# Reordered tail of the mixer: last unit's finish, low parts and out-projection split per batch, with new PSUM bank assignments

A Trainium2 kernel in raw Bass, reviewed for correctness before it was run.

## The reference

~~~python
import numpy as np
import jax
import jax.numpy as jnp
def _softmax(x, axis=-1):
    return jax.nn.softmax(x, axis=axis)
def _gelu(x):
    return jax.nn.gelu(x, approximate=True)
def _silu(x):
    return jax.nn.silu(x)
def _sigmoid(x):
    return jax.nn.sigmoid(x)
def _layernorm(x, axis=-1, eps=1e-05):
    m = jnp.mean(x, axis=axis, keepdims=True)
    v = jnp.var(x, axis=axis, keepdims=True)
    return (x - m) / jnp.sqrt(v + eps)
def _scatter_add(tgt, idx, src, axis=0):
    return tgt.at[idx].add(src)
def _segment_sum(src, seg, n):
    return jax.ops.segment_sum(src, seg, n)
kernel_name = 'mk_seq_preln_d1_jaxref_r8_edafed'
def setup_inputs(seed: int=0):
    np.random.seed(seed)
    _w = jnp.asarray
    def _L0_attn_setup():
        import jax, jax.numpy as jnp
        import numpy as np
        B, S, HID = (2, 256, 512)
        H, P, N, G, K = (128, 64, 128, 8, 4)
        INTER = H * P
        CONV_DIM = INTER + 2 * G * N
        CHUNK = 128
        EPS = 1e-05
        DT_MIN, DT_MAX = (0.0, 100.0)
        def _segsum(a):
            c = a.shape[-1]
            s = jnp.cumsum(a, axis=-1)
            diff = s[..., :, None] - s[..., None, :]
            mask = jnp.tril(jnp.ones((c, c), dtype=bool))
            return jnp.where(mask, diff, -jnp.inf)
        key = jax.random.key(seed)
        ks = jax.random.split(key, 4)
        proj = INTER + CONV_DIM + H
        return {'x': jax.random.normal(ks[0], (B, S, HID), jnp.float32), 'in_proj_w': jax.random.normal(ks[1], (proj, HID), jnp.float32) * 0.02, 'conv_w': jax.random.normal(ks[2], (CONV_DIM, 1, K), jnp.float32) * 0.2, 'conv_b': jnp.zeros((CONV_DIM,), jnp.float32), 'dt_bias': jnp.ones((H,), jnp.float32), 'A_log': jnp.log(jnp.arange(1, H + 1, dtype=jnp.float32)), 'D': jnp.ones((H,), jnp.float32), 'norm_w': jnp.ones((INTER,), jnp.float32), 'out_proj_w': jax.random.normal(ks[3], (HID, INTER), jnp.float32) * 0.02}
    _L0_attn_in = _L0_attn_setup()
    def _L0_ffn_setup():
        import jax, jax.numpy as jnp
        import numpy as np
        B_SZ, S, D_IN, D_OUT = (4, 512, 512, 512)
        E, R = (16, 16)
        key = jax.random.key(seed)
        ks = jax.random.split(key, 6)
        x = jax.random.normal(ks[0], (B_SZ, S, D_IN), dtype=jnp.float32)
        W = jax.random.normal(ks[1], (D_OUT, D_IN), dtype=jnp.float32) * (1.0 / np.sqrt(D_IN))
        b = jax.random.normal(ks[2], (D_OUT,), dtype=jnp.float32) * 0.01
        A = jax.random.normal(ks[3], (E, R, D_IN), dtype=jnp.float32) * (1.0 / np.sqrt(D_IN))
        Bw = jax.random.normal(ks[4], (E, D_OUT, R), dtype=jnp.float32) * (1.0 / np.sqrt(R))
        probs = jax.random.uniform(ks[5], (E,), dtype=jnp.float32)
        probs = probs / jnp.sum(probs)
        return {'x': x, 'W': W, 'b': b, 'A': A, 'B': Bw, 'probs': probs}
    _L0_ffn_in = _L0_ffn_setup()
    _d = {'L0_attn_x': _L0_attn_in['x'], 'L0_attn_in_proj_w': _L0_attn_in['in_proj_w'], 'L0_attn_conv_w': _L0_attn_in['conv_w'], 'L0_attn_conv_b': _L0_attn_in['conv_b'], 'L0_attn_dt_bias': _L0_attn_in['dt_bias'], 'L0_attn_A_log': _L0_attn_in['A_log'], 'L0_attn_D': _L0_attn_in['D'], 'L0_attn_norm_w': _L0_attn_in['norm_w'], 'L0_attn_out_proj_w': _L0_attn_in['out_proj_w'], 'L0_ffn_W': _L0_ffn_in['W'], 'L0_ffn_b': _L0_ffn_in['b'], 'L0_ffn_A': _L0_ffn_in['A'], 'L0_ffn_B': _L0_ffn_in['B'], 'L0_ffn_probs': _L0_ffn_in['probs']}
    _x0 = _d['L0_attn_x']
    _d['L0_attn_x'] = jax.random.normal(jax.random.fold_in(jax.random.key(seed), 1), (2, 512, 512), dtype=_x0.dtype)
    del _x0
    return _d
def reference(L0_attn_x, L0_attn_in_proj_w, L0_attn_conv_w, L0_attn_conv_b, L0_attn_dt_bias, L0_attn_A_log, L0_attn_D, L0_attn_norm_w, L0_attn_out_proj_w, L0_ffn_W, L0_ffn_b, L0_ffn_A, L0_ffn_B, L0_ffn_probs):
    def _L0_attn_ref(x, in_proj_w, conv_w, conv_b, dt_bias, A_log, D, norm_w, out_proj_w):
        import jax, jax.numpy as jnp
        import numpy as np
        B, S, HID = (2, 256, 512)
        H, P, N, G, K = (128, 64, 128, 8, 4)
        INTER = H * P
        CONV_DIM = INTER + 2 * G * N
        CHUNK = 128
        EPS = 1e-05
        DT_MIN, DT_MAX = (0.0, 100.0)
        def _segsum(a):
            c = a.shape[-1]
            s = jnp.cumsum(a, axis=-1)
            diff = s[..., :, None] - s[..., None, :]
            mask = jnp.tril(jnp.ones((c, c), dtype=bool))
            return jnp.where(mask, diff, -jnp.inf)
        b, s, _ = x.shape
        proj = jnp.einsum('bsd,ed->bse', x, in_proj_w)
        gate = proj[..., :INTER]
        hBC = proj[..., INTER:INTER + CONV_DIM]
        dt = proj[..., INTER + CONV_DIM:]
        xc = jnp.transpose(hBC, (0, 2, 1))
        xc = jax.lax.conv_general_dilated(xc, conv_w, (1,), [(K - 1, 0)], dimension_numbers=('NCH', 'OIH', 'NCH'), feature_group_count=CONV_DIM)
        xc = xc + conv_b[None, :, None]
        hBC = jax.nn.silu(jnp.transpose(xc, (0, 2, 1)))
        hs = hBC[..., :INTER].reshape(b, s, H, P)
        Bm = hBC[..., INTER:INTER + G * N].reshape(b, s, G, N)
        Cm = hBC[..., INTER + G * N:].reshape(b, s, G, N)
        A = -jnp.exp(A_log)
        dt = jnp.clip(jax.nn.softplus(dt + dt_bias), DT_MIN, DT_MAX)
        rep = H // G
        Bh = jnp.repeat(Bm, rep, axis=2)
        Ch = jnp.repeat(Cm, rep, axis=2)
        nc = s // CHUNK
        xch = (hs * dt[..., None]).reshape(b, nc, CHUNK, H, P)
        Bc = Bh.reshape(b, nc, CHUNK, H, N)
        Cc = Ch.reshape(b, nc, CHUNK, H, N)
        A_dt = (dt * A).reshape(b, nc, CHUNK, H).transpose(0, 3, 1, 2)
        A_cum = jnp.cumsum(A_dt, axis=-1)
        L = jnp.exp(_segsum(A_dt))
        Y_diag = jnp.einsum('bzlhn,bzshn,bhzls,bzshp->bzlhp', Cc, Bc, L, xch)
        decay_states = jnp.exp(A_cum[..., -1:] - A_cum)
        states = jnp.einsum('bzlhn,bhzl,bzlhp->bzhpn', Bc, decay_states, xch)
        states_p = jnp.concatenate([jnp.zeros_like(states[:, :1]), states], axis=1)
        A_last = jnp.pad(A_cum[..., -1], ((0, 0), (0, 0), (1, 0)))
        decay_chunk = jnp.exp(_segsum(A_last))
        new_states = jnp.einsum('bhzc,bchpn->bzhpn', decay_chunk, states_p)
        prev = new_states[:, :-1]
        Y_off = jnp.einsum('bzlhn,bzhpn,bhzl->bzlhp', Cc, prev, jnp.exp(A_cum))
        Y = (Y_diag + Y_off).reshape(b, s, H, P) + hs * D[None, None, :, None]
        y = Y.reshape(b, s, INTER)
        g = y * jax.nn.silu(gate)
        gg = g.reshape(b, s, G, INTER // G)
        var = jnp.mean(gg * gg, axis=-1, keepdims=True)
        gg = gg * jax.lax.rsqrt(var + EPS)
        out = gg.reshape(b, s, INTER) * norm_w
        return jnp.einsum('bsi,oi->bso', out, out_proj_w)
    def _L0_ffn_ref(x, W, b, A, B, probs):
        import jax, jax.numpy as jnp
        import numpy as np
        B_SZ, S, D_IN, D_OUT = (4, 512, 512, 512)
        E, R = (16, 16)
        out = jnp.einsum('bsd,od->bso', x, W) + b
        h = jnp.einsum('bsd,erd->bser', x, A)
        contrib = jnp.einsum('bser,e,eor->bso', h, probs, B)
        return out + contrib
    x = L0_attn_x
    x = x + _L0_attn_ref(_layernorm(x, axis=-1), L0_attn_in_proj_w, L0_attn_conv_w, L0_attn_conv_b, L0_attn_dt_bias, L0_attn_A_log, L0_attn_D, L0_attn_norm_w, L0_attn_out_proj_w)
    x = x + _L0_ffn_ref(_layernorm(x, axis=-1), L0_ffn_W, L0_ffn_b, L0_ffn_A, L0_ffn_B, L0_ffn_probs)
    return x
_drawn_inputs = setup_inputs
def setup_inputs(seed=0):
    import zlib
    import numpy as np
    out = dict(_drawn_inputs(seed))
    spreads = {'L0_attn_conv_b': (0.0, 0.1),
     'L0_attn_dt_bias': (1.0, 0.6),
     'L0_attn_D': (1.0, 0.2),
     'L0_attn_norm_w': (1.0, 0.2)}
    factors = {'L0_attn_A_log': 8.0, 'L0_ffn_b': 8.0}
    for name, (base, spread) in spreads.items():
        noise = np.random.default_rng([zlib.crc32(name.encode()), seed]).standard_normal(out[name].shape)
        drawn = base * np.exp(spread * noise) if base else spread * noise
        out[name] = jnp.asarray(drawn.astype(out[name].dtype))
    for name, factor in factors.items():
        out[name] = (out[name] * factor).astype(out[name].dtype)
    return out
~~~

## The kernel before

This version passed the check below.

Parts that the change does not touch are left out, as marked.

~~~python
from contextlib import ExitStack
import numpy as np
import concourse.bass as bass
from concourse import mybir
F32 = mybir.dt.float32
F32R = mybir.dt.float32r
ALU = mybir.AluOpType
ACT = mybir.ActivationFunctionType
BATCH, SEQ, HID = 2, 512, 512
HEADS, HEAD_DIM, STATE, GROUPS, TAPS = 128, 64, 128, 8, 4
INTER = HEADS * HEAD_DIM
P = 128
CHUNKS = SEQ // P
LATER = CHUNKS - 1
KT = HID // P
UNITS = INTER // GROUPS // P
PAIR = P // HEAD_DIM
GH = HEADS // GROUPS
HALF = UNITS // 2
ALL = GROUPS * UNITS
GROUP_TILES = 2 + 2 * UNITS
NEXT_B, NEXT_C = 12, 15
TILES = 2 + GROUPS * GROUP_TILES - 2
NORM_EPS = 1e-5
DT_MAX = 100.0
RAW, SPLIT, RING = 3, 3, 4
PRELOADED = RAW + SPLIT
TABLE_STORES = 16 * 2
DMA_SCRATCH = 8192
# ... lines 30 to 55 left out
def build(nc, x, w_in, w_dt, conv_bc, unit_cols, dt_bias, a_log, w_out, w_dense, lora_a, lora_b, probs,
          bias, out):
    scratch = lambda name, shape: nc.dram_tensor(name, shape, F32, kind="Internal").ap()
# ... lines 59 to 65 left out
    with ExitStack() as ctx:
        sb = lambda name, shape, dt=F32: ctx.enter_context(nc.sbuf_tensor(name, shape, dt))
        psum = lambda name, shape: ctx.enter_context(nc.psum_tensor(name, shape, F32))
# ... lines 69 to 80 left out
        sem = lambda name: ctx.enter_context(nc.semaphore(name))
# ... lines 82 to 93 left out
def prologue(nc, banks, x_high, x_low, mixed, ident, causal, eps_col, buffers, loads, counts, x_tokens, w_dt,
# ... lines 95 to 102 left out
    TB = BATCH * CHUNKS
    ER = lora_a.shape[0] // P
    TURNS = 4
    with ExitStack() as ctx:
        sb = lambda name, shape, dt=F32: ctx.enter_context(nc.sbuf_tensor(name, shape, dt))
        sem = lambda name: ctx.enter_context(nc.semaphore(name))
# ... lines 109 to 275 left out
        def _(s):
# ... lines 277 to 293 left out
            def inverse_of(b):
                s.wait_ge(log_ready, b + 1)
                s.activation(inverse[:, b], logged[:, b], ACT.Exp, scale=-1.0).then_inc(inverse_ready, 1)
            s.wait_ge(ident_ready, 5)
            s.activation(warm[:], eps_col[:], ACT.Sqrt)
            for tb in range(TB + 2):
# ... lines 300 to 303 left out
                if tb == 4:
                    s.wait_ge(small_in, 48)
                    s.activation(wdt_high[:], wdt[:], ACT.Copy).then_inc(wdt_ready, 1)
            s.activation(a_neg[:], alog[:], ACT.Exp).then_inc(a_exp_ready, 1)
            for t in range(SPLIT):
                s.wait_ge(raw_in[t], 16)
                s.activation(w_high[:, t], raw[:, t], ACT.Copy).then_inc(w_high_ready, 1)
            exp_of(0)
            exp_of(1)
# ... lines 313 to 320 left out
            def high_part(t):
                s.wait_ge(raw_in[t % RAW], 32)
                s.wait_ge(projected, BATCH * (t + 1 - SPLIT))
                s.activation(w_high[:, t % SPLIT], raw[:, t % RAW], ACT.Copy).then_inc(w_high_ready, 1)
            def table_of(i):
                b, kind = i // 3, i % 3
                s.wait_ge(table_turned, i + 1)
                s.activation(table[:, b, :, kind].rearrange("p g (h c) -> p c g h", c=CHUNKS),
                             bank[4 + i % 2].rearrange("p (c g h) -> p c g h", c=CHUNKS, g=2 * GROUPS),
                             ACT.Copy).then_inc(table_ready, 1)
            def growth(b):
                s.wait_ge(sums_ready, b + 1)
# ... lines 333 to 338 left out
                s.wait_ge(grown_ready, b + 1)
                s.activation(chunk_decay[:, b], grown[:, b, P - 1::P], ACT.Copy).then_inc(chunk_ready, 1)
            s.wait_ge(tap_bc_in, 16)
            bc_tap0(0, head_bank[:])
            high_part(3)
            s.wait_ge(lora_in, 48)
            for r in range(ER):
                s.activation(lb[:, r], lb[:, r], ACT.Copy, scale=pr[:, r:r + 1]).then_inc(lora_ready, 1)
            bc_tap0(1, g_bank[:])
            high_part(4)
# ... lines 349 to 357 left out
            for k in range(KT):
                s.wait_ge(lora_product, k + 1)
                s.activation(dense[:, k], head_bank[:, k % 2], ACT.Copy).then_inc(lora_out, 1)
        @block.vector
        def _(v):
# ... lines 363 to 371 left out
            def normed(tb):
# ... lines 373 to 376 left out
                v.tensor_scalar(xn[:, tb % 2], xt[:, tb], moments[:, tb, 0:1], rstd[:, tb:tb + 1],
                                ALU.subtract, ALU.mult).then_inc(xn_ready, 1)
            def low_of(tb):
                b, c = tb // CHUNKS, tb % CHUNKS
                at = slice(c * P, (c + 1) * P)
                v.wait_ge(high_ready, tb + 1)
                v.tensor_tensor(x_low[:, b, :, at], bank[tb % TURNS][:].rearrange("p (k t) -> p k t", k=KT),
                                x_high[:, b, :, at].bitcast(F32), ALU.subtract).then_inc(low_ready, 1)
            def z_of(b):
                v.wait_ge(dt_product, b + 1)
                v.tensor_scalar(z[:, b], bank[4 + b][:], dtb[:, 0:1], None, ALU.add).then_inc(z_ready, 1)
            def one_plus_of(b):
                v.wait_ge(exp_ready, b + 1)
                v.tensor_scalar(one_plus[:, b], small[:, b], 1.0, None, ALU.add).then_inc(one_ready, 1)
            def lost_of(b):
                v.wait_ge(one_ready, b + 1)
                v.scalar_tensor_tensor(out=lost[:, b], in0=one_plus[:, b], scalar=1.0, in1=small[:, b],
                                       op0=ALU.subtract, op1=ALU.subtract).then_inc(lost_ready, 1)
            def ratio_of(b):
                v.wait_ge(lost_ready, b + 1)
                v.wait_ge(inverse_ready, b + 1)
                v.tensor_tensor(lost[:, b], lost[:, b], inverse[:, b], ALU.mult).then_inc(ratio_ready, 1)
            def log1p_of(b):
                v.wait_ge(ratio_ready, b + 1)
                v.wait_ge(log_ready, b + 1)
                v.tensor_tensor(logged[:, b], logged[:, b], lost[:, b], ALU.subtract).then_inc(log1p_ready, 1)
            def softplus_of(b):
                v.wait_ge(z_ready, b + 1)
                v.wait_ge(log1p_ready, b + 1)
                v.scalar_tensor_tensor(out=dt[:, b], in0=z[:, b], scalar=0.0, in1=logged[:, b], op0=ALU.max,
                                       op1=ALU.add).then_inc(softplus_ready, 1)
            def clipped(b):
                v.wait_ge(softplus_ready, b + 1)
                v.tensor_scalar(dt[:, b], dt[:, b], DT_MAX, 0.0, ALU.min, ALU.max).then_inc(dt_ready, 1)
            def dta_of(b):
                v.wait_ge(dt_ready, b + 1)
                v.tensor_scalar(dta[:, b], dt[:, b], a_neg[:, 0:1], None, ALU.mult).then_inc(dta_ready, 1)
            def sums_of(b):
                v.wait_ge(dta_ready, b + 1)
# ... lines 416 to 420 left out
            def bc_tap(i, t, src):
# ... lines 422 to 425 left out
                v.scalar_tensor_tensor(out=bc_conv[:, t, :, i:], in0=src[:, :, 0:SEQ - i],
                                       scalar=tap_bc[:, t, TAPS - 1 - i:TAPS - i], in1=bc_conv[:, t, :, i:],
                                       op0=ALU.mult, op1=ALU.add)\
                 .then_inc(bc_tap_chain if i < TAPS - 1 else bc_conv_ready, 1)
            def tap(i):
                if i == 1:
# ... lines 432 to 434 left out
                v.scalar_tensor_tensor(out=hs[:, 0, :, i:], in0=x_bank[:, :, 0:SEQ - i],
                                       scalar=cols[:, 0, TAPS - 1 - i:TAPS - i], in1=hs[:, 0, :, i:],
                                       op0=ALU.mult, op1=ALU.add).then_inc(tap_chain if i < TAPS - 1 else conv_ready, 1)
            for tb in range(TB + 3):
                if tb < TB:
# ... lines 440 to 448 left out
                if tb == 5:
                    v.wait_ge(wdt_ready, 1)
                    v.tensor_tensor(wdt_low[:], wdt[:], wdt_high[:].bitcast(F32), ALU.subtract).then_inc(wdt_ready, 1)
            v.wait_ge(a_exp_ready, 1)
            v.tensor_scalar(a_neg[:], a_neg[:], -1.0, None, ALU.mult).then_inc(a_ready, 1)
            z_of(0)
            z_of(1)
# ... lines 456 to 475 left out
                bc_tap(i, 1, g_bank)
            for i in range(1, TAPS):
                tap(i)
            v.wait_ge(causal_ready, 1)
def mixer(nc, banks, x_high, x_low, mixed, ident, causal, eps_col, buffers, loads, counts, w_in, conv_bc,
          unit_cols, w_out, bias, dense_dram, sums_dram, grown_dram, table_dram, chunk_dram, out_tokens):
    x_bank, g_bank, d_bank, heads = banks
    out_bank = [x_bank[:, 0], x_bank[:, 1], d_bank[:, 0], d_bank[:, 1]]
    head_bank = [heads[:, 0], heads[:, 1]]
    raw, w_high, w_low, tap_bc, cols, bc_conv, hs, scores, grown_rows = buffers
    raw_in, tap_bc_in, cols_in, (sums_stored, grown_stored, tables_stored), dense_stored, sums_in, grown_in = loads
    (w_high_ready, w_low_ready, projected, bc_tap0_ready, bc_tap_chain, bc_conv_ready, tap0_ready, tap_chain,
     conv_ready) = counts
    TB = BATCH * CHUNKS
    DT, SUMS, DECAY = range(3)
    with ExitStack() as ctx:
        sb = lambda name, shape, dt=F32: ctx.enter_context(nc.sbuf_tensor(name, shape, dt))
        sem = lambda name: ctx.enter_context(nc.semaphore(name))
        out_high, out_low = sb("out_high", [P, RING, HID], F32R), sb("out_low", [P, RING, HID], F32R)
# ... lines 495 to 519 left out
        (bc_silu, b_turned, b_tok_ready, bc_product, bc_ready, c_ready, squares_turned, var_done, std_ready, rstd_ready, out_done,
         added, mixed_ready) = (
            sem(n) for n in ("bc_silu", "b_turned", "b_tok_ready", "bc_product", "bc_ready", "c_ready", "squares_turned", "var_done",
                             "std_ready", "rstd_ready", "out_done", "added", "mixed_ready"))
        dense, dense_high, dense_low = x_high[:, 0].bitcast(F32), x_low[:, 0], x_high[:, 0]
        bias_row = bc_conv[:, 0, 0]
        xn = hs[:, 0]
        xt_high, xt_low = w_high, w_low
        xn_bank = [g_bank[:, 0], g_bank[:, 1]]
        product_bank = [heads[:, 0], heads[:, 1], x_bank[:, 0], x_bank[:, 1]]
        stats, moments = sb("stats2", [P, TB, 6]), sb("moments2", [P, TB, 2])
        std, rstd = sb("std2", [P, TB]), sb("rstd2", [P, TB])
        (dense_in, bias_in, mean_ready, ln_std_ready, ln_rstd_ready, xn_ready, xt_turned, xt_high_ready, xt_ready,
         product, biased, ready, stored) = (
            sem(n) for n in ("dense_in", "bias_in", "mean_ready", "ln_std_ready", "ln_rstd_ready", "xn_ready2",
                             "xt_turned", "xt_high_ready", "xt_ready",
                             "product", "biased", "result_ready", "stored2"))
        stats_link, dense_high_ready, dense_low_ready = (
            sem(n) for n in ("stats_link", "dense_high_ready", "dense_low_ready"))
        block = ctx.enter_context(nc.Block())
        def table_of(kind, b, q):
            return tables[:, b, q // HALF, kind, PAIR * (q % HALF):PAIR * (q % HALF + 1)]
        @block.sync
        def _(sp):
            def load_weight(g, at):
                n, slot = tile_number(g, at), (2 + at) % RAW
                sp.wait_ge(w_low_ready, n + 1 - RAW)
                sp.dma_start(raw[:, slot].rearrange("p k f -> p (k f)"), w_in[n]).then_inc(raw_in[slot], 16)
            def load_out(k, s):
                reached(sp, out_low_ready, k - 1)
                sp.dma_start(out_raw[:, s], w_out[k]).then_inc(out_raw_in[s], 16)
            def load_sums(k, s, b):
                reached(sp, diag_done, BATCH * (k - 2) + b + 1)
                sp.dma_start(scores[:, s, b].rearrange("p r c l -> p (r c l)"),
                             sums_dram[b * ALL + k].partition_broadcast(P)).then_inc(sums_in[s][b], 16)
            def load_grown(k, b):
                reached(sp, y_sum, BATCH * (k - 1) + b + 1)
# ... lines 557 to 626 left out
        def _(pe):
            def project(g, at, b, to):
                n, slot = tile_number(g, at), (2 + at) % SPLIT
                if b == 0:
# ... lines 631 to 642 left out
            def diagonal(k, s, b):
                if k == 0:
                    pe.wait_ge(b_tok_ready, 1)
                pe.wait_ge(scores_ready, BATCH * k + b + 1)
                pe.wait_ge(xdt_ready, BATCH * k + b + 1)
                for c in range(CHUNKS):
# ... lines 649 to 658 left out
            def turn_hs(k, s, b):
# ... lines 660 to 663 left out
                mm.then_inc(turned, 1)
            def bc_of(b, to):
                for c in range(CHUNKS):
                    at = slice(c * P, (c + 1) * P)
                    mm = pe.matmul(to[:, b, at], bc_conv[:, 0, b, at], bc_conv[:, 1, b, at], start=True, stop=True)
                mm.then_inc(bc_product, 1)
            def turn_b(b, to):
                for c in range(LATER):
                    mm = pe.transpose(to[:, b, c * P:(c + 1) * P], bc_conv[:, 0, b, c * P:(c + 1) * P], ident[:])
                mm.then_inc(b_turned, 1)
            def turn_squares():
                for tb in range(TB):
                    b, at = tb // CHUNKS, slice(tb % CHUNKS * P, (tb % CHUNKS + 1) * P)
                    mm = pe.transpose(g_bank[:, b, at], square_sum[:, b, at], ident[:])
                mm.then_inc(squares_turned, 1)
            def out_part(j, c, i):
                b, q, at = j % 2, flushed(j)[i], slice(c * P, (c + 1) * P)
                pe.matmul(out_bank[c], y_high[:, q, b, at], out_high[:, q], start=(i == 0), stop=False)
                pe.matmul(out_bank[c], y_high[:, q, b, at], out_low[:, q], start=False, stop=False)
                return pe.matmul(out_bank[c], y_low[:, q, b, at], out_high[:, q], start=False, stop=(i == 1))
            def out_product(j, c):
                out_part(j, c, 0)
                out_part(j, c, 1).then_inc(out_done, 1)
            def turn_xn(tb):
                pe.wait_ge(xn_ready, tb + 1)
                if tb >= 2:
                    pe.wait_ge(xt_ready, tb - 1)
                for k in range(KT):
                    mm = pe.transpose(xn_bank[tb % 2][:, k * P:(k + 1) * P], xn[:, tb % 2, k * P:(k + 1) * P],
                                      ident[:])
                mm.then_inc(xt_turned, 1)
            def product_of(tb):
                to = product_bank[tb % len(product_bank)]
                pe.wait_ge(xt_ready, tb + 1)
                if tb == 0:
                    pe.wait_ge(dense_low_ready, KT)
                if tb in (2, 3):
                    pe.wait_ge(added, emptied(ALL + 1, tb - 2))
                if tb >= len(product_bank):
                    pe.wait_ge(ready, tb + 1 - len(product_bank))
                for k in range(KT):
                    high, low = xt_high[:, tb % SPLIT, k], xt_low[:, tb % SPLIT, k]
# ... lines 706 to 713 left out
            def body(g, last):
                for j in range(UNITS):
# ... lines 716 to 721 left out
                    if ahead:
                        pe.wait_ge(conv_ready, k + 1)
                        for b in range(BATCH):
                            reached(pe, added, emptied(k - 1, b))
# ... lines 726 to 742 left out
                            reached(pe, var_done, g)
                        if j in (5, 6) and not last:
                            pe.wait_ge(bc_conv_ready, 2 * (g + 1) + j - 4)
                        if turn_over:
                            pe.wait_ge(bc_ready, g + 2)
                        for b in range(BATCH):
                            project(ahead[0], x_at + 1, b, g_bank[:, b])
                    if j == 0:
                        pe.wait_ge(c_ready, g + 1)
                    for b in range(BATCH):
                        carry(k, b)
                    if k > 1:
                        pe.wait_ge(y_low_ready, k - j % 2)
                        pe.wait_ge(out_low_ready, k - j % 2)
                        for c in (0, 1):
                            if ahead:
                                pe.wait_ge(conv_ready, k + 2)
                            else:
                                pe.wait_ge(added, emptied(k - 1, c))
                            out_product(j, c)
                    if j in (4, 5) and not last:
                        pe.wait_ge(gate_ready, BATCH * (k + 2))
                        for b in range(BATCH):
                            project(g, (NEXT_B, NEXT_C)[j - 4], b, g_bank[:, b])
                    if ahead:
                        for b in range(BATCH):
                            turn_hs(k + 1, (j + 1) % 2, b)
                    if j == 0 and g > 0:
                        pe.wait_ge(square_added, (UNITS - 1) * g)
                        pe.wait_ge(gate_ready, BATCH * (k + 2))
# ... lines 773 to 784 left out
                project(0, 1, b, g_bank[:, b])
            pe.wait_ge(bc_silu, 1)
            turn_b(0, heads)
            turn_b(1, heads)
            pe.wait_ge(bc_silu, 2)
            for b in range(BATCH):
                bc_of(b, d_bank)
            over_groups(pe, body)
            later_outs(UNITS - 1, ALL - 1)
            pe.wait_ge(out_low_ready, ALL)
            for c in range(CHUNKS):
                pe.wait_ge(added, emptied(ALL - 1, c))
                out_part(UNITS, c, 0)
            pe.wait_ge(y_low_ready, ALL)
            for c in range(CHUNKS):
                out_part(UNITS, c, 1).then_inc(out_done, 1)
            pe.wait_ge(square_added, (UNITS - 1) * GROUPS)
            turn_squares()
            for c in range(CHUNKS):
                pe.wait_ge(added, emptied(ALL, c))
                out_product(UNITS + 1, c)
            turn_xn(0)
            turn_xn(1)
            product_of(0)
            for tb in range(2, TB):
                turn_xn(tb)
                product_of(tb - 1)
            product_of(TB - 1)
        @block.scalar
        def _(s):
            def high_part(g, at):
                n, slot = tile_number(g, at), (2 + at) % SPLIT
                s.wait_ge(raw_in[slot], 16 * (n // RAW + 1) if isinstance(n, int) else
                          16 * (GROUP_TILES // RAW * g + (2 + at) // RAW + 1))
                reached(s, projected, BATCH * (n + 1 - SPLIT))
                s.activation(w_high[:, slot], raw[:, slot], ACT.Copy).then_inc(w_high_ready, 1)
            def differences(k, g, q, b):
                if q % HALF == 0:
# ... lines 823 to 830 left out
            def decays(k, q, b):
                s.wait_ge(relu_ready, BATCH * k + b + 1)
                s.activation(scores[:, q % 2, b], scores[:, q % 2, b], ACT.Exp, scale=-1.0).then_inc(exp_ready, 1)
            def tap0(g, q, k):
                if q % HALF == 0:
# ... lines 836 to 845 left out
            def silu_hs(k, i):
                s.wait_ge(conv_ready, k + 1)
                s.activation(hs[:, i], hs[:, i], ACT.Silu).then_inc(hs_ready, 1)
            def silu_bc(g, t):
                s.wait_ge(bc_conv_ready, 2 * g + t + 1)
                s.activation(bc_conv[:, t], bc_conv[:, t], ACT.Silu).then_inc(bc_silu, 1)
            def silu_gate(g, q, k, b):
                s.wait_ge(projected, BATCH * tile_number(g, place(g, q) + 1) + b + 1)
                s.activation(gate[:, q % 2, b], g_bank[:, b], ACT.Silu).then_inc(gate_ready, 1)
            def keep_b(g, turned_b):
                s.wait_ge(b_turned, BATCH * (g + 1))
# ... lines 857 to 859 left out
            def keep_c(g):
                s.wait_ge(bc_silu, 2 * g + 2)
                reached(s, carried, BATCH * UNITS * g)
                s.activation(c_feat[:], bc_conv[:, 1], ACT.Copy).then_inc(c_ready, 1)
            def finish(g, q, k):
                s.wait_ge(y_ready, BATCH * (k + 1))
                reached(s, out_done, CHUNKS * (k - 2))
                s.activation(y_high[:, q % RING], y[:], ACT.Copy, scale=norm_col[:, q:q + 1]).then_inc(y_high_ready, 1)
                if q == 0:
                    reached(s, squares_turned, g)
                    s.activation(square_sum[:], y[:], ACT.Square).then_inc(squared, 1)
                else:
                    s.activation(gate[:, q % 2], y[:], ACT.Square).then_inc(squared, 1)
            def group_std(done):
                s.wait_ge(var_done, done)
                reached(s, rstd_ready, done - 1)
                s.activation(g_std[:], squares[:], ACT.Sqrt, bias=eps_col[:], scale=1.0 / (INTER // GROUPS))\
                 .then_inc(std_ready, 1)
            def norm_std(pair):
                s.wait_ge(mean_ready, pair + 1)
                at = slice(2 * pair, 2 * pair + 2)
                s.activation(std[:, at], moments[:, at, 1], ACT.Sqrt, bias=eps_col[:]).then_inc(ln_std_ready, 1)
            def body(g, last):
                for j in range(UNITS + 1 if last else UNITS):
                    k = UNITS * g + j
                    prev, now, ahead = (unit(g, last, j + i) for i in range(-1, 2))
                    splits = splits_of(g, last, j) if now else []
                    if now and j == 0:
                        if g > 0:
                            keep_b(g, g_bank)
                        keep_c(g)
                    if j in (5, 6) and not last:
                        bc_tap0(g, j - 5)
                    if prev:
                        finish(*prev)
                    if now:
                        s.wait_ge(out_raw_in[j % 2], 16 * (HALF * g + j // 2 + 1))
                        reached(s, out_done, CHUNKS * (k - 2))
                        s.activation(out_high[:, j % RING], out_raw[:, j % 2], ACT.Copy).then_inc(out_high_ready, 1)
                    if j == 1 and g > 0:
                        group_std(g)
                    if ahead:
                        tap0(*ahead)
# ... lines 903 to 920 left out
                    if last and j == UNITS - 1:
                        s.wait_ge(dense_in, 16)
                        for i in range(KT):
                            s.activation(dense_high[:, i], dense[:, i], ACT.Copy).then_inc(dense_high_ready, 1)
            silu_bc(0, 0)
            silu_bc(0, 1)
# ... lines 927 to 950 left out
        def _(v):
            def tap(i, g, q, k):
# ... lines 953 to 956 left out
                v.scalar_tensor_tensor(out=hs[:, q % 2, :, i:], in0=x_bank[:, :, 0:SEQ - i],
                                       scalar=cols[:, q, TAPS - 1 - i:TAPS - i], in1=hs[:, q % 2, :, i:],
                                       op0=ALU.mult, op1=ALU.add).then_inc(tap_chain if i < TAPS - 1 else conv_ready, 1)
            def bc_tap(i, m, t):
                if i == 1:
# ... lines 962 to 964 left out
                v.scalar_tensor_tensor(out=bc_conv[:, t, :, i:], in0=g_bank[:, :, 0:SEQ - i],
                                       scalar=tap_bc[:, t, TAPS - 1 - i:TAPS - i], in1=bc_conv[:, t, :, i:],
                                       op0=ALU.mult, op1=ALU.add)\
                 .then_inc(bc_tap_chain if i < TAPS - 1 else bc_conv_ready, 1)
            def y_low_part(q, k):
                v.wait_ge(y_high_ready, k + 1)
                v.scalar_tensor_tensor(out=y_low[:, q % RING], in0=y[:], scalar=norm_col[:, q:q + 1],
                                       in1=y_high[:, q % RING].bitcast(F32), op0=ALU.mult, op1=ALU.subtract)\
                 .then_inc(y_low_ready, 1)
            def score(g, q, k, b):
                if q == 0:
                    v.wait_ge(bc_ready, g + 1)
                v.wait_ge(exp_ready, BATCH * k + b + 1)
                at = scores[:, q % 2, b].rearrange("p r c l -> p r (c l)")
                v.tensor_tensor(at, at, bc[:, b].rearrange("p c l -> p (c l)").unsqueeze(1)
                                .to_broadcast([P, PAIR, SEQ]), ALU.mult).then_inc(scores_ready, 1)
            def carried_state(g, q, k, b):
                u = BATCH * k + b
                if q % HALF == 0:
                    v.wait_ge(chunk_in[b][q // HALF], 16 * (g + 1))
                v.wait_ge(states_added, u + 1)
                reached(v, carried, u - 1)
                v.tensor_copy(state[:, b, 0].rearrange("p r d -> p (r d)"), head_bank[b][:, 0:P]).then_inc(state_link, 1)
                for c in range(1, LATER):
                    v.wait_ge(state_link, u * (LATER - 1) + c)
                    for r in range(PAIR):
                        at = c * P + r * HEAD_DIM
                        op = v.scalar_tensor_tensor(
                            out=state[:, b, c, r], in0=state[:, b, c - 1, r],
                            scalar=chunk_tab[:, b, PAIR * q + r, c:c + 1], in1=head_bank[b][:, at:at + HEAD_DIM],
                            op0=ALU.mult, op1=ALU.add)
                    op.then_inc(state_link if c < LATER - 1 else state_ready, 1)
            def carry_part(k, b):
                u = BATCH * k + b
                v.wait_ge(carried, u + 1)
                v.wait_ge(grown_in[b], 32 * (k + 1))
                rows = grown[:, b].rearrange("p c l -> p (c l)")
                v.tensor_tensor(rows, head_bank[b][:, 0:LATER * P], rows, ALU.mult).then_inc(carry_scaled, 1)
            def skip(q, k):
                v.wait_ge(diag_done, BATCH * (k + 1))
                reached(v, squared, k)
                v.scalar_tensor_tensor(out=y[:], in0=hs[:, q % 2], scalar=d_col[:, q:q + 1], in1=d_bank[:],
                                       op0=ALU.mult, op1=ALU.add).then_inc(skip_added, 1)
            def add_carry(k, b):
                u = BATCH * k + b
                v.wait_ge(carry_scaled, u + 1)
                v.wait_ge(skip_added, k + 1)
                v.tensor_tensor(y[:, b, P:], y[:, b, P:], grown[:, b].rearrange("p c l -> p (c l)"), ALU.add)\
# ... lines 1013 to 1023 left out
            def keep_bc(g, src):
                v.wait_ge(bc_product, BATCH * (g + 1))
                reached(v, scores_ready, BATCH * UNITS * g)
                v.tensor_tensor(bc[:].rearrange("p b c l -> p (b c) l"),
                                src[:].rearrange("p b (c l) -> p (b c) l", c=CHUNKS),
                                causal[:].unsqueeze(1).to_broadcast([P, TB, P]), ALU.mult).then_inc(bc_ready, 1)
            def add_outs(g, j, cs):
                k, b = UNITS * g + j, j % 2
                for c in cs:
                    to = acc[:, CHUNKS * b + c]
                    v.wait_ge(out_done, CHUNKS * (k - 2) + c + 1)
                    if j % UNITS in (2, 3):
                        v.tensor_copy(to, out_bank[c]).then_inc(added, 1)
                    else:
                        v.wait_ge(added, emptied(k - 2, c))
                        v.tensor_tensor(to, out_bank[c], to, ALU.add).then_inc(added, 1)
            def normed_out(done, at):
                v.wait_ge(added, emptied(UNITS * done + at // CHUNKS, at % CHUNKS))
                v.scalar_tensor_tensor(out=mixed[:, at], in0=acc[:, at], scalar=g_rstd[:, at:at + 1],
                                       in1=mixed[:, at], op0=ALU.mult, op1=ALU.add).then_inc(mixed_ready, 1)
            def squares_of(done):
                v.wait_ge(squares_turned, done)
                reached(v, std_ready, done - 1)
                v.tensor_reduce(squares[:], g_bank[:].rearrange("p b (c l) -> p (b c) l", c=CHUNKS),
                                mybir.AxisListType.X, ALU.add).then_inc(var_done, 1)
            def group_rstd(done):
                v.wait_ge(std_ready, done)
# ... lines 1051 to 1053 left out
            def norm_stats(pair):
                v.wait_ge(mixed_ready, TB * (GROUPS - 1) + 2 * (pair + 1))
                for tb in (2 * pair, 2 * pair + 1):
                    op = v.bn_stats(stats[:, tb], mixed[:, tb])
                op.then_inc(stats_link, 1)
            def norm_moments(pair):
                v.wait_ge(stats_link, pair + 1)
                for tb in (2 * pair, 2 * pair + 1):
                    op = v.bn_aggr(moments[:, tb], stats[:, tb])
# ... lines 1063 to 1067 left out
            def normed(tb):
# ... lines 1069 to 1072 left out
                v.tensor_scalar(xn[:, tb % 2], mixed[:, tb], moments[:, tb, 0:1], rstd[:, tb:tb + 1],
                                ALU.subtract, ALU.mult).then_inc(xn_ready, 1)
            def low_of(tb):
                v.wait_ge(xt_high_ready, tb + 1)
# ... lines 1077 to 1079 left out
            def result(tb):
                v.wait_ge(product, tb + 1)
                v.wait_ge(biased, tb + 1)
                v.tensor_tensor(mixed[:, tb], product_bank[tb % len(product_bank)], mixed[:, tb], ALU.add).then_inc(ready, 1)
            def body(g, last):
                for j in range(UNITS):
# ... lines 1086 to 1096 left out
                    scores_here = last or j not in (5, 6)
                    if scores_here:
                        score(g, j, k, 0)
                    if k > 2:
                        add_outs(g, j - 1, (3,))
                    if scores_here:
                        score(g, j, k, 1)
                    if j == UNITS - 1 and not last:
                        keep_bc(g + 1, g_bank)
                    if prev:
                        y_low_part(prev[1], prev[2])
                    if j == 1 and g > 0:
                        group_rstd(g)
                    if g > 0:
                        for at in {1: (0, 1), 2: (2, 3, 4), 3: (5, 6, 7)}.get(j, ()):
                            normed_out(g, at)
                    if ahead:
                        tap(1, *ahead)
                    for b in range(BATCH):
                        carried_state(*now, b)
                    if ahead:
                        tap(2, *ahead)
                        tap(3, *ahead)
                    skip(j, k)
                    for b in range(BATCH):
                        carry_part(k, b)
                    for b in range(BATCH):
                        add_carry(k, b)
                    if k > 1:
                        add_outs(g, j, (0, 1))
                    if j in (4, 5) and not last:
                        for b in range(BATCH):
                            score(*ahead, b)
            keep_bc(0, d_bank)
            over_groups(v, body)
            y_low_part(UNITS - 1, ALL - 1)
            add_outs(GROUPS - 1, UNITS - 1, (2, 3))
            add_outs(GROUPS - 1, UNITS, range(CHUNKS))
            squares_of(GROUPS)
            group_rstd(GROUPS)
            def summed(pair):
                for tb in (2 * pair, 2 * pair + 1):
                    normed_out(GROUPS, tb)
            summed(0)
            norm_stats(0)
            norm_moments(0)
            summed(1)
# ... lines 1144 to 1180 left out
        def _(pool):
# ... lines 1182 to 1186 left out
            def add_squares(g, q, k):
                pool.wait_ge(squared, k + 1)
                if q == 0:
                    return
                reached(pool, square_added, (UNITS - 1) * g + q - 1)
                pool.tensor_tensor(square_sum[:], square_sum[:], gate[:, q % 2], ALU.add).then_inc(square_added, 1)
            def gated(q, k, b):
                u = BATCH * k + b
                pool.wait_ge(y_sum, u + 1)
                pool.wait_ge(gate_ready, u + 1)
                pool.tensor_tensor(y[:, b], y[:, b], gate[:, q % 2, b], ALU.mult).then_inc(y_ready, 1)
            def decayed(q, k, b):
                u = BATCH * k + b
# ... lines 1200 to 1203 left out
                                   col.unsqueeze(3).to_broadcast([P, LATER, PAIR, HEAD_DIM]), ALU.mult)\
                    .then_inc(xdecay_ready, 1)
            def body(g, last):
                for j in range(UNITS):
                    k = UNITS * g + j
                    prev = unit(g, last, j - 1)
                    splits = splits_of(g, last, j)
                    for b in range(BATCH):
                        decayed(j, k, b)
                    for at in splits[:1]:
                        low_part(*at)
                    if prev:
                        add_squares(*prev)
                    pool.wait_ge(out_high_ready, k + 1)
                    pool.tensor_tensor(out_low[:, j % RING], out_raw[:, j % 2], out_high[:, j % RING].bitcast(F32),
                                       ALU.subtract).then_inc(out_low_ready, 1)
                    for at in splits[1:]:
                        low_part(*at)
                    for b in range(BATCH):
# ... lines 1223 to 1226 left out
            for k in range(KT):
                pool.wait_ge(dense_high_ready, k + 1)
                pool.tensor_tensor(dense_low[:, k], dense[:, k], dense_high[:, k].bitcast(F32), ALU.subtract)\
                    .then_inc(dense_low_ready, 1)
            pool.wait_ge(bias_in, 16)
            for tb in range(TB):
                pool.wait_ge(xn_ready, tb + 1)
                pool.tensor_tensor(mixed[:, tb], mixed[:, tb], bias_row, ALU.add).then_inc(biased, 1)
def kernel(**inputs):
    from concourse import bacc
# ... lines 1237 to 1268 left out
    args = [nc.dram_tensor(k, v.shape, F32, kind="ExternalInput").ap() for k, v in arrays.items()]
    out = nc.dram_tensor("out", a["attn_x"].shape, F32, kind="ExternalOutput").ap()
# ... lines 1271 to 1274 left out
~~~

## The change

The change shortens the tail of the mixer, where the last unit's gating, split and out projection ran one after another. The last unit's high and low parts are made one batch at a time, and carry scaling and carry addition alternate per batch. The final out product gets its own banks (`last_bank`), so its first half can start before the previous product is emptied. The closing dense product moves to `d_bank` and `heads`, and some vector and tensor work in the last trip is reordered to reach the critical chain sooner.

~~~diff
--- before.py
+++ after.py
@@ -481,8 +481,9 @@
           unit_cols, w_out, bias, dense_dram, sums_dram, grown_dram, table_dram, chunk_dram, out_tokens):
     x_bank, g_bank, d_bank, heads = banks
     out_bank = [x_bank[:, 0], x_bank[:, 1], d_bank[:, 0], d_bank[:, 1]]
     head_bank = [heads[:, 0], heads[:, 1]]
+    last_bank = head_bank + out_bank[0:2]
     raw, w_high, w_low, tap_bc, cols, bc_conv, hs, scores, grown_rows = buffers
     raw_in, tap_bc_in, cols_in, (sums_stored, grown_stored, tables_stored), dense_stored, sums_in, grown_in = loads
     (w_high_ready, w_low_ready, projected, bc_tap0_ready, bc_tap_chain, bc_conv_ready, tap0_ready, tap_chain,
      conv_ready) = counts
@@ -525,19 +526,22 @@
         bias_row = bc_conv[:, 0, 0]
         xn = hs[:, 0]
         xt_high, xt_low = w_high, w_low
         xn_bank = [g_bank[:, 0], g_bank[:, 1]]
-        product_bank = [heads[:, 0], heads[:, 1], x_bank[:, 0], x_bank[:, 1]]
+        product_bank = [d_bank[:, 0], d_bank[:, 1], heads[:, 0], heads[:, 1]]
         stats, moments = sb("stats2", [P, TB, 6]), sb("moments2", [P, TB, 2])
         std, rstd = sb("std2", [P, TB]), sb("rstd2", [P, TB])
         (dense_in, bias_in, mean_ready, ln_std_ready, ln_rstd_ready, xn_ready, xt_turned, xt_high_ready, xt_ready,
          product, biased, ready, stored) = (
             sem(n) for n in ("dense_in", "bias_in", "mean_ready", "ln_std_ready", "ln_rstd_ready", "xn_ready2",
                              "xt_turned", "xt_high_ready", "xt_ready",
                              "product", "biased", "result_ready", "stored2"))
-        stats_link, dense_high_ready, dense_low_ready = (
-            sem(n) for n in ("stats_link", "dense_high_ready", "dense_low_ready"))
+        stats_link, dense_high_ready, dense_low_ready, last_high_ready, last_low_ready = (
+            sem(n) for n in ("stats_link", "dense_high_ready", "dense_low_ready", "last_high_ready",
+                             "last_low_ready"))
         block = ctx.enter_context(nc.Block())
+        def bank_of(j, c):
+            return last_bank[c] if j == UNITS + 1 else out_bank[c]
         def table_of(kind, b, q):
             return tables[:, b, q // HALF, kind, PAIR * (q % HALF):PAIR * (q % HALF + 1)]
         @block.sync
         def _(sp):
@@ -677,11 +681,12 @@
                     mm = pe.transpose(g_bank[:, b, at], square_sum[:, b, at], ident[:])
                 mm.then_inc(squares_turned, 1)
             def out_part(j, c, i):
                 b, q, at = j % 2, flushed(j)[i], slice(c * P, (c + 1) * P)
-                pe.matmul(out_bank[c], y_high[:, q, b, at], out_high[:, q], start=(i == 0), stop=False)
-                pe.matmul(out_bank[c], y_high[:, q, b, at], out_low[:, q], start=False, stop=False)
-                return pe.matmul(out_bank[c], y_low[:, q, b, at], out_high[:, q], start=False, stop=(i == 1))
+                to = bank_of(j, c)
+                pe.matmul(to, y_high[:, q, b, at], out_high[:, q], start=(i == 0), stop=False)
+                pe.matmul(to, y_high[:, q, b, at], out_low[:, q], start=False, stop=False)
+                return pe.matmul(to, y_low[:, q, b, at], out_high[:, q], start=False, stop=(i == 1))
             def out_product(j, c):
                 out_part(j, c, 0)
                 out_part(j, c, 1).then_inc(out_done, 1)
             def turn_xn(tb):
@@ -748,19 +753,22 @@
                         for b in range(BATCH):
                             project(ahead[0], x_at + 1, b, g_bank[:, b])
                     if j == 0:
                         pe.wait_ge(c_ready, g + 1)
+                    if not ahead:
+                        pe.wait_ge(added, emptied(k - 1, 0))
+                        out_product(j, 0)
                     for b in range(BATCH):
                         carry(k, b)
-                    if k > 1:
+                    if k > 1 and ahead:
                         pe.wait_ge(y_low_ready, k - j % 2)
                         pe.wait_ge(out_low_ready, k - j % 2)
                         for c in (0, 1):
-                            if ahead:
-                                pe.wait_ge(conv_ready, k + 2)
-                            else:
-                                pe.wait_ge(added, emptied(k - 1, c))
+                            pe.wait_ge(conv_ready, k + 2)
                             out_product(j, c)
+                    if not ahead:
+                        pe.wait_ge(added, emptied(k - 1, 1))
+                        out_product(j, 1)
                     if j in (4, 5) and not last:
                         pe.wait_ge(gate_ready, BATCH * (k + 2))
                         for b in range(BATCH):
                             project(g, (NEXT_B, NEXT_C)[j - 4], b, g_bank[:, b])
@@ -790,19 +798,26 @@
             for b in range(BATCH):
                 bc_of(b, d_bank)
             over_groups(pe, body)
             later_outs(UNITS - 1, ALL - 1)
-            pe.wait_ge(out_low_ready, ALL)
+            pe.wait_ge(y_low_ready, ALL - 1)
             for c in range(CHUNKS):
                 pe.wait_ge(added, emptied(ALL - 1, c))
                 out_part(UNITS, c, 0)
-            pe.wait_ge(y_low_ready, ALL)
+            pe.wait_ge(carry_scaled, BATCH * ALL)
+            for c in (0, 1):
+                out_part(UNITS + 1, c, 0)
+            pe.wait_ge(out_low_ready, ALL)
+            pe.wait_ge(last_low_ready, 1)
             for c in range(CHUNKS):
                 out_part(UNITS, c, 1).then_inc(out_done, 1)
+            pe.wait_ge(last_low_ready, 2)
+            for c in (0, 1):
+                out_part(UNITS + 1, c, 1).then_inc(out_done, 1)
             pe.wait_ge(square_added, (UNITS - 1) * GROUPS)
             turn_squares()
-            for c in range(CHUNKS):
-                pe.wait_ge(added, emptied(ALL, c))
+            for c in (2, 3):
+                pe.wait_ge(added, emptied(ALL, c - 2))
                 out_product(UNITS + 1, c)
             turn_xn(0)
             turn_xn(1)
             product_of(0)
@@ -869,8 +884,16 @@
                     reached(s, squares_turned, g)
                     s.activation(square_sum[:], y[:], ACT.Square).then_inc(squared, 1)
                 else:
                     s.activation(gate[:, q % 2], y[:], ACT.Square).then_inc(squared, 1)
+            def finish_last():
+                q = UNITS - 1
+                reached(s, out_done, CHUNKS * (ALL - 2))
+                for b in range(BATCH):
+                    s.wait_ge(y_ready, BATCH * (ALL - 1) + b + 1)
+                    s.activation(y_high[:, q % RING, b], y[:, b], ACT.Copy, scale=norm_col[:, q:q + 1])\
+                     .then_inc(last_high_ready, 1)
+                s.activation(gate[:, q % 2], y[:], ACT.Square).then_inc(squared, 1)
             def group_std(done):
                 s.wait_ge(var_done, done)
                 reached(s, rstd_ready, done - 1)
                 s.activation(g_std[:], squares[:], ACT.Sqrt, bias=eps_col[:], scale=1.0 / (INTER // GROUPS))\
@@ -889,9 +912,11 @@
                             keep_b(g, g_bank)
                         keep_c(g)
                     if j in (5, 6) and not last:
                         bc_tap0(g, j - 5)
-                    if prev:
+                    if j == UNITS:
+                        finish_last()
+                    elif prev:
                         finish(*prev)
                     if now:
                         s.wait_ge(out_raw_in[j % 2], 16 * (HALF * g + j // 2 + 1))
                         reached(s, out_done, CHUNKS * (k - 2))
@@ -970,8 +995,14 @@
                 v.wait_ge(y_high_ready, k + 1)
                 v.scalar_tensor_tensor(out=y_low[:, q % RING], in0=y[:], scalar=norm_col[:, q:q + 1],
                                        in1=y_high[:, q % RING].bitcast(F32), op0=ALU.mult, op1=ALU.subtract)\
                  .then_inc(y_low_ready, 1)
+            def last_y_low(b):
+                q = UNITS - 1
+                v.wait_ge(last_high_ready, b + 1)
+                v.scalar_tensor_tensor(out=y_low[:, q % RING, b], in0=y[:, b], scalar=norm_col[:, q:q + 1],
+                                       in1=y_high[:, q % RING, b].bitcast(F32), op0=ALU.mult, op1=ALU.subtract)\
+                 .then_inc(last_low_ready, 1)
             def score(g, q, k, b):
                 if q == 0:
                     v.wait_ge(bc_ready, g + 1)
                 v.wait_ge(exp_ready, BATCH * k + b + 1)
@@ -1032,12 +1063,12 @@
                 for c in cs:
                     to = acc[:, CHUNKS * b + c]
                     v.wait_ge(out_done, CHUNKS * (k - 2) + c + 1)
                     if j % UNITS in (2, 3):
-                        v.tensor_copy(to, out_bank[c]).then_inc(added, 1)
+                        v.tensor_copy(to, bank_of(j, c)).then_inc(added, 1)
                     else:
                         v.wait_ge(added, emptied(k - 2, c))
-                        v.tensor_tensor(to, out_bank[c], to, ALU.add).then_inc(added, 1)
+                        v.tensor_tensor(to, bank_of(j, c), to, ALU.add).then_inc(added, 1)
             def normed_out(done, at):
                 v.wait_ge(added, emptied(UNITS * done + at // CHUNKS, at % CHUNKS))
                 v.scalar_tensor_tensor(out=mixed[:, at], in0=acc[:, at], scalar=g_rstd[:, at:at + 1],
                                        in1=mixed[:, at], op0=ALU.mult, op1=ALU.add).then_inc(mixed_ready, 1)
@@ -1102,9 +1133,9 @@
                     if scores_here:
                         score(g, j, k, 1)
                     if j == UNITS - 1 and not last:
                         keep_bc(g + 1, g_bank)
-                    if prev:
+                    if prev and ahead:
                         y_low_part(prev[1], prev[2])
                     if j == 1 and g > 0:
                         group_rstd(g)
                     if g > 0:
@@ -1116,22 +1147,29 @@
                         carried_state(*now, b)
                     if ahead:
                         tap(2, *ahead)
                         tap(3, *ahead)
-                    skip(j, k)
-                    for b in range(BATCH):
-                        carry_part(k, b)
-                    for b in range(BATCH):
-                        add_carry(k, b)
+                        skip(j, k)
+                        for b in range(BATCH):
+                            carry_part(k, b)
+                        for b in range(BATCH):
+                            add_carry(k, b)
+                    else:
+                        skip(j, k)
+                        for b in range(BATCH):
+                            carry_part(k, b)
+                            add_carry(k, b)
+                        y_low_part(prev[1], prev[2])
                     if k > 1:
                         add_outs(g, j, (0, 1))
                     if j in (4, 5) and not last:
                         for b in range(BATCH):
                             score(*ahead, b)
             keep_bc(0, d_bank)
             over_groups(v, body)
-            y_low_part(UNITS - 1, ALL - 1)
             add_outs(GROUPS - 1, UNITS - 1, (2, 3))
+            for b in range(BATCH):
+                last_y_low(b)
             add_outs(GROUPS - 1, UNITS, range(CHUNKS))
             squares_of(GROUPS)
             group_rstd(GROUPS)
             def summed(pair):
@@ -1209,8 +1247,10 @@
                     prev = unit(g, last, j - 1)
                     splits = splits_of(g, last, j)
                     for b in range(BATCH):
                         decayed(j, k, b)
+                    if last and j == UNITS - 1:
+                        pool.wait_ge(scores_ready, BATCH * ALL)
                     for at in splits[:1]:
                         low_part(*at)
                     if prev:
                         add_squares(*prev)
~~~

## The check

The check is the build for the chip, then a run in the instruction-level simulator with its race detector on. The run must end, and the outputs must be finite and agree with the reference within bounds. The ways it can end:

A. it passes
B. a data race: two accesses to the same memory (SBUF, PSUM or DRAM) that nothing orders, a PSUM bank conflict among them
C. a semaphore race: a wait that different increments can meet, or an increment or clear that is not ordered with a wait and can change what the wait sees
D. deadlock or hang: instructions wait on each other for ever, whether the build finds the cycle, the simulator stops, or the run times out
E. NaN or inf turns up in an output or on the way
F. wrong values: finite, but they differ from the reference by more than the check allows
G. a read of memory that was never written or still holds another tile's data, or an access out of bounds
H. the build refuses the kernel: no space, an operand or instruction that the hardware rules do not allow, or a check of the builder such as low-precision accumulation
I. the chip stops the program with an error

## The review, before the run

Numbers used: UNITS = 8, ALL = 64, BATCH = 2, CHUNKS = 4, RING = 4. In the vector and tensor bodies the only trip with no `ahead` is g = 7, j = 7, k = 63. Its `prev` is unit 62.

**Buffer `y` in the last trip (least trusted).** `y` is a single buffer for both batches. `skip` writes `out=y[:]`, `add_carry` updates `y[:, b, P:]`, `gated` on the pool engine multiplies `y[:, b]` in place, and `finish` and `y_low_part` read `y[:]`. The arguments of `y_low_part(q, k)` select only the `y_low`/`y_high` ring slot and `norm_col`. They do not select a version of `y`.

Before the change, `y_low_part(prev[1], prev[2])` ran ahead of `skip(j, k)` in every trip that had a `prev`. Vector program order therefore put the read of unit 62's `y` ahead of the overwrite, and the `state_link` waits in `carried_state` between them covered that read. `skip` itself waits only for `diag_done` and `squared`, which covers the scalar reads.

Now `if prev and ahead:` drops that call in the last trip. The `else` branch runs `skip`, then `carry_part`/`add_carry` for both batches, then `y_low_part(prev[1], prev[2])`. By then `y` holds unit 63.

The moved read waits only for `y_high_ready` ≥ 63, which unit 62's `finish` met long before. Meanwhile `gated(7, 63, b)` needs `y_sum` ≥ 127 or 128 and an old `gate_ready`. The additions of unit 63 supply that `y_sum`, and they come just before the moved read.

Pool therefore writes `y[:, b]` while vector reads `y[:]`. Pool never waits on `y_low_ready`, and vector waits on no `y_ready` here, so neither order is enforced. The read also follows `add_carry(63, 1)` on vector with no wait on its increment, although this file links such same-engine dependencies elsewhere.

Even without a detector the values are wrong. `y_low` of unit 62 becomes `y63*norm62 - y_high62`, so high plus low gives unit 63's data in unit 62's place for both batches.

**Weights of unit 62 in the tail.** `out_part(UNITS, c, 0)` reads `out_low` slot 2 before `wait_ge(out_low_ready, ALL)`. The last earlier wait shown is for 62, and unit 62 needs 63. It follows only indirectly. `y_low_ready` ≥ 63 needs `y_high_ready` 63, which needs `y_ready` 126, which pool raises in trip 62, apparently after the `out_low` subtraction. This is thin but probably ordered.

**Last unit's split.** `last_y_low(b)` waits `last_high_ready` ≥ b+1. Scalar raises that after `y_ready` ≥ 127 + b, so this read is ordered. PE waits `last_low_ready` 1 for product 64 (batch 0) and 2 for product 65 (batch 1), which match.

**`y_low_ready` count.** It now ends at 63, and the PE tail asks for ALL-1 = 63. In trip 63 the dropped wait was for 62, and trip 62 had already waited for 62.

**`out_done` and `added` order.** The sequence is product 64 chunks 0 to 3, then product 65 chunks 0, 1, then 2, 3. This agrees with `CHUNKS * (k - 2) + c + 1`.

**PSUM.**
- Product 65 chunks 0, 1 open in `heads` after `carry_scaled` ≥ 128, so the vector reads of those banks are over.
- Chunks 2, 3 use `x_bank` after `added` reaches `emptied(ALL, 0)` and `emptied(ALL, 1)`.
- Both open groups have their own banks, so no `start` clears another group's bits (the Trainium skill, PSUM page).
- `product_of(0)` and `product_of(1)` use `d_bank`, last emptied by `add_outs` of product 64. The later vector chain through `xt_ready` covers that.
- Tiles 2, 3 use `heads` and wait for `emptied(ALL + 1, tb - 2)`.

**Deadlock.** Pool's new wait for `scores_ready` ≥ 128 needs vector's scores of unit 63. In the code shown these depend on scalar decays and not on later pool work. `finish_last` waits `out_done` ≥ 248, which is products up to 63, issued by the body and `later_outs` without need of the last `y_ready`. No cycle found.

**Shapes and dtypes.** The per-batch slices match their full forms, and nothing new is refused by the build.

The race detector should report the unordered `y` accesses before the outputs are compared.

A 3%, B 84%, C 1%, D 3%, E 1%, F 6%, G 1%, H 1%, I 0%

Forecast: B

## The result

The version failed with a data race.

~~~text
RaceCondition: Single-core race (core 0)
READ(y) without proper synchronization with prior op WRITE(y) which is DVE instruction #1906, but this READ is only synchronized with DVE instructions through #1905.
Prior Instruction I-18767 : DVE TensorTensor wait:S[skip_added]>=64 out=[dt.float32@y_set+640:[[1024, 128], [1, 384]]] in=[dt.float32@y_set+640:[[1024, 128], [1, 384]], dt.float32@grown_rows_set+384:[[768, 128], [1, 384]]] op=AluOpType.add  update:S[y_sum]++1
Current Instruction I-18769 : DVE TensorScalarPtr wait:S[y_high_ready]>=63 out=[dt.float32r@y_low_set+2048:[[4096, 128], [1, 1024]]] in=[dt.float32@y_set:[[1024, 128], [1, 1024]], dt.float32@cols_set+48:[[56, 128], [7, 1]], dt.float32@y_high_set+2048:[[4096, 128], [1, 1024]]] op0=AluOpType.mult reverse0=False op1=AluOpType.subtract reverse1=False apply_transpose=False is_tensor_scalar_addr=False is_scalar_tensor_tensor=True is_tensor_tensor_scan=False negate_second_output=False  update:S[y_low_ready]++1
~~~

## The repair

A later version passed the same check. Against the failing version:

~~~diff
--- before.py
+++ after.py
@@ -1148,23 +1148,24 @@
                     if ahead:
                         tap(2, *ahead)
                         tap(3, *ahead)
                         skip(j, k)
                         for b in range(BATCH):
                             carry_part(k, b)
                         for b in range(BATCH):
                             add_carry(k, b)
                     else:
+                        y_low_part(prev[1], prev[2])
+                        v.wait_ge(y_low_ready, k)
                         skip(j, k)
                         for b in range(BATCH):
                             carry_part(k, b)
                             add_carry(k, b)
-                        y_low_part(prev[1], prev[2])
                     if k > 1:
                         add_outs(g, j, (0, 1))
                     if j in (4, 5) and not last:
                         for b in range(BATCH):
                             score(*ahead, b)
             keep_bc(0, d_bank)
             over_groups(v, body)
             add_outs(GROUPS - 1, UNITS - 1, (2, 3))
             for b in range(BATCH):
~~~

## Which parts matter

Each of these was run through the same check:

- only the part of the repair at lines 1157 to 1157 (from `skip(j, k)`) of the failing version: failed with a data race, as before
- only the part of the repair at lines 1161 to 1161 (from `y_low_part(prev[1], prev[2])`) of the failing version: deadlocked ("DeadlockException: Deadlock detected! / simulate(): machine quiescent with 13 timeline(s) still parked — deadlock: /   core 0 I-10950: parked on SemWait { wait: SyncWait { sync_type: semaphore, id: 204, ant_name: Some("y_low_ready"), wait_mode: sem_ge_imm, wait_value: Some(63), wait_reg: None }, receive_overhead_ns: 12 }")

## Why

`y` is one buffer for both batches and all units. `y_low_part(q, k)` chooses the `y_low` and `y_high` slots and the `norm_col` column from its arguments, but always reads `in0=y[:]`. It must therefore run before the next unit's `skip` writes `out=y[:]`.

Before the change it did so in every trip that had a `prev`. The change guards that call with `if prev and ahead:`, which drops it in the one trip without `ahead` (g = 7, j = 7, k = 63). It is called again at the end of the new `else` branch. The vector order there is `skip`, `carry_part` and `add_carry` for batch 0, the same for batch 1, then `y_low_part(prev[1], prev[2])` for unit 62.

The tool's numbers fit that trip:
- The prior write waits `S[skip_added]>=64`, which is `k + 1` for k = 63. Its output starts at `y_set+640` = 512 + 128, so it is `y[:, 1, P:]`, that is `add_carry(63, 1)`.
- The reader waits `S[y_high_ready]>=63`, so it is `y_low_part` for unit 62. It writes `y_low_set+2048`, which is slot 2 at 1024 elements a slot, and 6 % RING = 2.

`S[y_high_ready]>=63` was raised by unit 62's `finish`, before unit 63's `skip` could pass its wait for `squared`. It says nothing about `add_carry(63, 1)`. Nothing between the two waits for that instruction's `y_sum` increment, and being on the same engine does not order write and read. The message puts the write at DVE #1906 and the synchronisation at #1905.

The missing wait is only the visible half. `skip` had already replaced both batches of `y`, so the late read takes unit 63's data in any timing. By the code, pool's `gated`, released by `y_sum`, may also write `y` while vector reads it. The run does not report that pair.

The repair puts `y_low_part(prev[1], prev[2])` and `v.wait_ge(y_low_ready, k)` ahead of `skip`, and removes the late call. The early call restores the right version of `y`. With k = 63 the wait lets `skip` overwrite `y` only after unit 62's low part is complete. This cures the fault. A `y_sum` wait at the late place would order the reported pair and still read unit 63's values (not run).

The runs of parts show that both halves are needed:
- With only the insertion, the late call stays and the race remains.
- With only the deletion, the run deadlocks on `y_low_ready` at 63. The printed calls then raise it for units 0 to 61, which gives 62, and `last_y_low` raises `last_low_ready` instead. The waiter that fits is `pe.wait_ge(y_low_ready, ALL - 1)`, which PE reaches after `over_groups` and `later_outs`. The increment it needs belonged to vector's trip 63. That call is now absent, so this is a missing producer and not a cycle.

The new PSUM banks, `finish_last`, `last_y_low`, the per-batch alternation and pool's wait for `scores_ready` all stay in the version that passed. They are not the cause.

The evidence does not settle whether the added `v.wait_ge(y_low_ready, k)` is needed on its own, since no run separates it from the moved call. It also does not show which instruction I-10950 is beyond its semaphore and value.

## On a chip

It would do harm: by the code, `skip` of unit 63 has overwritten `y` before the read, so unit 62's low part is wrong in any timing and the output is wrong. The Trainium skill, page "VectorE: DVE Perf Modes", adds that a same-engine read directly after a write, with no semaphore between, returned stale data in the cases measured on trn2. No chip run is shown.

## The review in hindsight

The forecast was right. The deciding step was noticing that the arguments of `y_low_part` "do not select a version of `y`", then listing the vector order of the last trip. The review also named the reported pair: the read "follows `add_carry(63, 1)` on vector with no wait on its increment".

It put the weight on pool's `gated` against the vector read and gave the vector pair one sentence as an addition. The detector reported the vector pair. That pair can be read off two adjacent calls in one engine's stream, so it deserved first place. The pool pair follows from the printed waits, but no run reported it.

The doubt about `out_low` for unit 62 was closed as probably ordered. The repaired version keeps that order and passed.

## What to carry to other kernels

When a call is moved later in one engine's stream, list every buffer it reads and check that no instruction it now follows rewrites that buffer; a slot argument may select the output ring but not the input. A wait on an old count, such as `y_high_ready` here, does not order a read against newer writes, even on the same engine. When moving a call that increments a semaphore, keep exactly one copy: the late copy left in kept the race, and no copy left a waiter parked one count short.
